# A change to a kernel

A Trainium2 kernel in raw Bass. Each change is traced through the code before it is run; then its result is given, and at the end why.

## The inputs

From the reference program:

~~~python
kernel_name = 'mk_hybrid_d2_jaxref_r8_eb51c3'
~~~

The reference program's inputs, by name, type and shape:

~~~text
L0_attn_a_x: float32 [4, 1024, 128]
L0_attn_a_Wq: float32 [128, 128]
L0_attn_a_Wk: float32 [128, 128]
L0_attn_a_Wv: float32 [128, 128]
L0_attn_b_Wq: float32 [128, 128]
L0_attn_b_Wk: float32 [128, 128]
L0_attn_b_Wv: float32 [128, 128]
L0_attn_b_Wff: float32 [128, 128]
L0_attn_b_bff: float32 [128]
L0_ffn_router_prob: float32 [4, 256, 4]
L0_ffn_norm_w: float32 [128]
L0_ffn_norm_b: float32 [128]
L0_ffn_q_w: float32 [128, 128]
L0_ffn_q_b: float32 [128]
L0_ffn_k_w: float32 [128, 128]
L0_ffn_k_b: float32 [128]
L0_ffn_v_w: float32 [128, 128]
L0_ffn_v_b: float32 [128]
L0_ffn_o_w: float32 [128, 128]
L0_ffn_o_b: float32 [128]
L1_attn_a_Wq: float32 [128, 1024]
L1_attn_a_bq: float32 [1024]
L1_attn_a_Wk: float32 [128, 1024]
L1_attn_a_bk: float32 [1024]
L1_attn_a_Wv: float32 [128, 1024]
L1_attn_a_bv: float32 [1024]
L1_attn_a_Wproj: float32 [1024, 128]
L1_attn_a_bproj: float32 [128]
L1_attn_a_wq_feat: float32 [64, 32]
L1_attn_a_wk_feat: float32 [64, 32]
L1_attn_b_Wq: float32 [128, 128]
L1_attn_b_Wk: float32 [128, 128]
L1_attn_b_Wv: float32 [128, 128]
L1_attn_b_Wg1: float32 [128, 16]
L1_attn_b_Wg2: float32 [16, 128]
L1_attn_b_bg2: float32 [128]
L1_attn_b_Wg: float32 [128, 128]
L1_attn_b_g_norm_w: float32 [8]
L1_attn_b_Wo: float32 [128, 128]
L1_ffn_router_ln_scale: float32 [128]
L1_ffn_router_ln_bias: float32 [128]
L1_ffn_router_w: float32 [8, 128]
L1_ffn_router_b: float32 [8]
L1_ffn_expert_ln_scale: float32 [8, 128]
L1_ffn_expert_ln_bias: float32 [8, 128]
L1_ffn_w1: float32 [8, 512, 128]
L1_ffn_b1: float32 [8, 512]
L1_ffn_w2: float32 [8, 128, 512]
L1_ffn_b2: float32 [8, 128]
~~~

## The kernel

This version passes the check below. Parts that the changes do not touch are left out, as marked.

~~~python
from contextlib import ExitStack
import concourse.bass as bass
from concourse import mybir
F32 = mybir.dt.float32
F32R = mybir.dt.float32r
BF16 = mybir.dt.bfloat16
ALU = mybir.AluOpType
ACT = mybir.ActivationFunctionType
AX = mybir.AxisListType.X
P = 128
D = 128
B = 4
T = 1024
TILES = T // P
NT = B * TILES
BANK = 512
MASKED = -1.0e30
LN_EPS = 1e-5
class Core:
    def __init__(self, nc, ctx):
        self.nc, self.ctx = nc, ctx
        self.x = ctx.enter_context(nc.sbuf_tensor("x_resident", [P, NT, D], F32))
        self.ident = ctx.enter_context(nc.sbuf_tensor("ident", [P, P], F32))
        self.ident_bf = ctx.enter_context(nc.sbuf_tensor("ident_bf", [P, P], BF16))
        self.minus_half = ctx.enter_context(nc.sbuf_tensor("minus_half", [P, 2 * TILES], F32))
        self.one = ctx.enter_context(nc.sbuf_tensor("one", [P, 1], F32))
        self.bank = ctx.enter_context(nc.psum_tensor("banks", [P, 8, BANK], F32))
        self.passed = nc.alloc_semaphore(name="passed")
        self.stage = ""
    def sem(self, name):
        return self.nc.alloc_semaphore(name=f"{self.stage}_{name}")
    def sbuf(self, stage_ctx, name, shape, dtype=F32):
        return stage_ctx.enter_context(self.nc.sbuf_tensor(f"{self.stage}_{name}", shape, dtype))
def wait_past(engine, semaphore, value):
    if not (isinstance(value, int) and value <= 0):
        engine.wait_ge(semaphore, value)
def wait_apart(core, engine, semaphore, value):
    engine.wait_ge(semaphore, value)
    engine.sem_inc(core.passed, 1)
def tile_at(x, tile):
    return x[:, bass.ds(tile, 1), :].rearrange("p o d -> p (o d)")
def load_stage(core, x_dram):
    nc = core.nc
    core.stage = "load"
# ... lines 45 to 66 left out
    core.stage = "store"
# ... lines 68 to 75 left out
class LayerNorm:
    STEPS = 2 * TILES
    def __init__(self, core, ctx, name="ln"):
        self.core = core
        self.stats = core.sbuf(ctx, f"{name}_stats", [P, TILES, 6])
        self.moments = core.sbuf(ctx, f"{name}_moments", [P, TILES, 2])
        self.rstd = core.sbuf(ctx, f"{name}_rstd", [P, TILES])
        self.padded = core.sbuf(ctx, f"{name}_padded", [P, TILES])
        self.steps = core.sem(f"{name}_steps")
        self.padded_ready = core.sem(f"{name}_padded_ready")
        self.scaled = core.sem(f"{name}_scaled")
    def moments_of(self, dve, it):
        before = it * self.STEPS
        for i in range(TILES):
            dve.bn_stats(self.stats[:, i, :], tile_at(self.core.x, it * TILES + i)).then_inc(self.steps, 1)
        wait_apart(self.core, dve, self.steps, before + TILES)
        for i in range(TILES):
            dve.bn_aggr(self.moments[:, i, :], self.stats[:, i, :]).then_inc(self.steps, 1)
    def rstd_of(self, pool, it):
        wait_apart(self.core, pool, self.steps, (it + 1) * self.STEPS)
        pool.tensor_scalar(self.padded[:], self.moments[:, :, 1], LN_EPS, None, ALU.add).then_inc(self.padded_ready, 1)
        pool.wait_ge(self.padded_ready, it + 1)
        pool.tensor_tensor(self.rstd[:], self.padded[:], self.core.minus_half[:, 0:TILES], ALU.pow).then_inc(self.scaled, 1)
def causal_stage(core, wq_t, wk_t, wv_t):
    nc, x, bank = core.nc, core.x, core.bank
    core.stage = "causal"
    scale = float(D) ** -0.5
    s_ = core.sem
    w_in, mask_made = s_("w_in"), s_("mask_made")
    normed, turned, ht_copied, projected, qkv_copied = (
        s_("normed"), s_("turned"), s_("ht_copied"), s_("projected"), s_("qkv_copied"))
    scored, masked, maxed, shifted, probs = s_("scored"), s_("masked"), s_("maxed"), s_("shifted"), s_("probs")
    p_turned, pt_copied, mixed, inverted, added = (
        s_("p_turned"), s_("pt_copied"), s_("mixed"), s_("inverted"), s_("added"))
    chunks = T // BANK
    groups = [(qt, g) for qt in range(TILES) for g in range(qt // 4 + 1)]
    NG = len(groups)
    with ExitStack() as ctx:
        sb = lambda name, shape, dtype=F32: core.sbuf(ctx, name, shape, dtype)
        ln = LayerNorm(core, ctx)
        wq, wk, wv = sb("wq", [P, D]), sb("wk", [P, D]), sb("wv", [P, D])
        above = sb("above", [P, P])
        h = sb("h", [P, TILES, D])
        h_t = sb("h_t", [P, T])
        q_t, k_t, v = sb("q_t", [P, T]), sb("k_t", [P, T]), sb("v", [P, TILES, D])
        top, shift, total, inverse = (sb("top", [P, TILES]), sb("shift", [P, TILES]), sb("total", [P, TILES]),
                                      sb("inverse", [P, TILES]))
# ... lines 123 to 140 left out
                def normalise(it):
                    dve.wait_ge(ln.scaled, it + 1)
                    wait_past(dve, turned, it * chunks)
                    for i in range(TILES):
                        dve.tensor_scalar(h[:, i, :], tile_at(x, it * TILES + i), ln.moments[:, i, 0:1],
                                          ln.rstd[:, i:i + 1], ALU.subtract, ALU.mult).then_inc(normed, 1)
# ... lines 147 to 276 left out
class Heads:
    GROUP = 4
    SLOTS = 3
    def __init__(self, core, ctx, name, heads, kind):
        nc = core.nc
        self.core, self.name, self.heads, self.kind = core, name, heads, kind
        self.width = D // heads
        self.groups = heads // self.GROUP
        self.total = B * self.groups
        self.pairs = [2, 1] if kind == F32R else [3, 2, 1]
        self.parts = len(self.pairs)
        self.rows = sum(self.pairs) * self.width
        self.span = min(n for n in (32, 64, 128) if n >= self.rows + 2)
        self.per_tile = min(2, P // self.span)
        self.slabs = self.GROUP // self.per_tile
        self.gw = self.GROUP * self.width
        shape = [self.total, self.slabs, self.per_tile, self.parts, self.width, T]
        dram_kind = F32 if kind == F32R else kind
        self.q_parts = nc.dram_tensor(f"{name}_q_parts", shape, dram_kind, kind="Internal").ap()
# ... lines 296 to 302 stand in the diff
        self.qk_in = [core.sem(f"qk_in{k}") for k in range(self.SLOTS)]
        self.parts_out = core.sem("parts_out")
        self.LOADS = self.per_tile * (self.parts + sum(self.pairs))
    def plain(self, ap):
        return ap.bitcast(F32) if self.kind == F32R else ap
    def rows_of(self, j, extra=0):
        base = j % self.per_tile * self.span
        return slice(base, base + self.rows + extra), j // self.per_tile
    def load(self, sp, n):
        k = n % self.SLOTS
        for h in range(self.per_tile):
            at = h * self.span
            for a, count in enumerate(self.pairs):
                end = at + count * self.width
                src = self.k_parts[n, :, h, 0:count].rearrange("s c e t -> (c e) s t")
                sp.dma_start(self.plain(self.k_stack[at:end, k]), src).then_inc(self.qk_in[k], 16)
                src = self.q_parts[n, :, h, a].rearrange("s e t -> e s t")
                for c in range(count):
                    rows = slice(at + c * self.width, at + (c + 1) * self.width)
                    sp.dma_start(self.plain(self.q_stack[rows, k]), src).then_inc(self.qk_in[k], 16)
                at = end
def experts(masked, lo, hi):
    if not masked:
        return [(lo, hi, D)]
    return [(2 * e, 2 * e + 2, D >> e) for e in range(lo // 2, hi // 2)]
def project_stage(core, hd, w, masked):
# ... lines 329 to 358 stand in the diff
                for tile, source in ((wq, w["q"]), (wk, w["k"]), (wv, w["v"])):
                    sp.dma_start(tile[:], source).then_inc(w_in, 16)
                sp.dma_start(out_bias[:], w["out_bias"].partition_broadcast(P)).then_inc(w_in, 16)
                if masked:
                    sp.dma_start(v_bias[:], w["v_bias"].partition_broadcast(P)).then_inc(w_in, 16)
                    for tile, source in ((q_bias, "q_bias"), (k_bias, "k_bias"), (norm_w, "norm_w"),
# ... lines 365 to 462 stand in the diff
                                vb = v_bias[:, g * hd.gw:(g + 1) * hd.gw].rearrange("p (j e) -> p j e", e=hd.width)
                                vb = vb.unsqueeze(1).broadcast_to([P, 4, hd.GROUP, hd.width])
# ... lines 465 to 543 stand in the diff
    s_ = core.sem
    G, W, T2 = hd.GROUP, hd.width, T // 2
    scale = float(D) ** -0.5
    LOADS, SLOTS, qk_in = hd.LOADS, hd.SLOTS, hd.qk_in
    q_stack, k_stack = hd.q_stack, hd.k_stack
# ... lines 549 to 551 left out
    shifted, probs, mixed, mix_copied, mix_turned, inverted, written = (
# ... lines 553 to 565 left out
    with ExitStack() as ctx:
        sb = lambda name, shape, dtype=F32: core.sbuf(ctx, name, shape, dtype)
# ... lines 568 to 574 left out
        with nc.Block() as block:
            @block.sync
            def _(sp):
                def shift_load(u):
                    qc = u % 2
                    sp.wait_ge(shift_copied, u + 1)
                    for part in range(2):
                        for h in range(hd.per_tile):
                            row = h * hd.span + hd.rows + part
                            heads = slice(part * G + h, part * G + G, hd.per_tile)
                            sp.dma_start(hd.plain(q_stack[row:row + 1, slot(u), :, qc * T2:(qc + 1) * T2]),
                                         hd.plain(shift_rows[heads, qc, :])).then_inc(shift_in, 16)
                sp.wait_ge(hd.parts_out, 32 * hd.parts * B)
                hd.load(sp, 2)
                for u in range(UNITS):
                    shift_load(u)
                    if u >= 2 and u % 2 == 0 and u // 2 + 2 < hd.total:
                        sp.wait_ge(shifted, u * ITEMS)
                        hd.load(sp, u // 2 + 2)
            @block.vector
            def _(dve):
# ... lines 596 to 600 left out
                def shifts(u):
# ... lines 602 to 605 left out
                    dve.tensor_scalar(shift[:, :, 0, :], top[:], -1.0, None, ALU.mult).then_inc(high_made, 1)
                    dve.wait_ge(high_made, u + 1)
                    dve.scalar_tensor_tensor(shift[:, :, 1, :], top[:], -1.0, shift[:, :, 0, :], ALU.mult,
                                             ALU.subtract).then_inc(shifts_made, 1)
                def write_mixed(u, at):
                    rows = bank[:, at, :].rearrange("p (i j r) -> p i j r", i=4, j=G)
                    dve.wait_ge(mix_turned, u + 1)
# ... lines 613 to 619 stand in the diff
                    maximum(0, m)
                shifts(0)
                for m in range(PAIRS // 2):
                    maximum(1, m)
# ... lines 624 to 635 left out
            def _(act):
                def exponential(u, kt, j):
                    n = 4 * kt + j
                    act.wait_ge(shifted, u * ITEMS + (n + 1))
                    if j == 0:
                        wait_past(act, mixed, u * TILES + (kt - 3))
                    act.activation(p[:, kt % 4, j, :], bank[:, ST + n % RING, :], ACT.Exp,
                                   scale=scale).then_inc(probs, 1)
                def copy_shifts(u):
                    act.wait_ge(shift_turned, u + 1)
                    wait_past(act, shift_in, (u - 1) * SHIFT_LOADS)
                    act.activation(shift_rows[:, u % 2, :], bank[0:8, special_place(u - 1) + 1, :],
                                   ACT.Copy).then_inc(shift_copied, 1)
                def copy_mix(u):
                    act.wait_ge(mixed, (u + 1) * TILES)
                    wait_past(act, mix_turned, u)
                    act.activation(mix[:], bank[:, MIX, :], ACT.Copy).then_inc(mix_copied, 1)
                copy_shifts(0)
                act.wait_ge(hd.parts_out, 32 * hd.parts * B)
                for u in range(UNITS):
                    for kt in range(TILES):
                        for j in range(G):
                            exponential(u, kt, j)
                            if kt == 0 and j == 3 and u:
                                copy_mix(u - 1)
                            if kt == 5 and j == 1 and u + 1 < UNITS:
# ... lines 662 to 664 left out
            def _(pe):
# ... lines 666 to 706 left out
                def mix_values(u, kt, c):
# ... lines 708 to 711 left out
                    cols = slice(c * P * 2, (c + 1) * P * 2)
# ... lines 713 to 756 left out
def turns(engine, count, turn):
    turn(0, True, False)
    with engine.Fori(1, count - 1) as it:
        turn(it, False, False)
    turn(count - 1, False, True)
def output_stage(core, hd, masked):
    nc, x, bank = core.nc, core.x, core.bank
# ... lines 764 to 813 stand in the diff
        project_stage(core, hd, w, masked)
        attend_stage(core, hd)
        output_stage(core, hd, masked)
class Front:
    def __init__(self, core, ctx, second_eps=None, spare=0):
        self.core, self.second_eps = core, second_eps
        self.ln = LayerNorm(core, ctx)
        self.h = core.sbuf(ctx, "h", [P, TILES, D + spare])
        self.h_t = core.sbuf(ctx, "h_t", [P, T])
        self.normed, self.turned, self.copied = core.sem("normed"), core.sem("turned"), core.sem("ht_copied")
        if second_eps is not None:
            self.second, self.both = core.sbuf(ctx, "second", [P, TILES]), core.sbuf(ctx, "both", [P, TILES])
            self.small = core.sem("small")
# ... lines 827 to 829 left out
    def normalise(self, dve, it):
        ln = self.ln
        if self.second_eps is None:
            dve.wait_ge(ln.scaled, it + 1)
            rstd = ln.rstd
        else:
            dve.wait_ge(self.small, (it + 1) * 5)
            rstd = self.both
        dve.wait_ge(self.turned, it * 2)
        for i in range(TILES):
            dve.tensor_scalar(self.h[:, i, 0:D], tile_at(self.core.x, it * TILES + i), ln.moments[:, i, 0:1],
                              rstd[:, i:i + 1], ALU.subtract, ALU.mult).then_inc(self.normed, 1)
    def on_gpsimd(self, pool, it):
        ln = self.ln
# ... lines 844 to 846 left out
        second, small, base = self.second, self.small, it * 5
# ... lines 848 to 871 left out
def kernel_attention_stage(core, w):
    nc, x, bank = core.nc, core.x, core.bank
    core.stage = "lin"
    s_ = core.sem
    H, DH, F, HT = 16, 64, 32, 4
    w_in, filled, made = s_("w_in"), s_("filled"), s_("made")
    prepared, prep_copied = s_("prepared"), s_("prep_copied")
    featured, q_ready, biased, k_ready = s_("featured"), s_("q_ready"), s_("biased"), s_("k_ready")
# ... lines 880 to 883 left out
    projected, added, residual, tiles_added = s_("projected"), s_("added"), s_("residual"), s_("tiles_added")
    with ExitStack() as ctx:
        sb = lambda name, shape, dtype=F32: core.sbuf(ctx, name, shape, dtype)
        front = Front(core, ctx, spare=1)
        wq, wk, wv, wo = (sb(n, [DH, H, D]) for n in ("wq", "wk", "wv", "wo"))
        fq, fk = sb("fq", [DH, F]), sb("fk", [DH, F])
        bq, bk, bv = sb("bq", [DH, H]), sb("bk", [DH, H]), sb("bv", [DH, H])
        out_bias = sb("out_bias", [P, D])
# ... lines 892 to 895 left out
        ones = sb("ones", [P, 1])
# ... lines 897 to 924 left out
                def turn(it, first, last):
                    if not last:
                        front.on_gpsimd(pool, it + 1)
                    pool.wait_ge(front.normed, (it + 1) * TILES)
                    for i in range(TILES):
                        row = tile_at(x, it * TILES + i)
                        pool.tensor_tensor(row, row, out_bias[:], ALU.add).then_inc(residual, 1)
# ... lines 932 to 1004 left out
                def turn(it, first, last):
                    wait_past(act, projected, it * 2)
                    for n in range(8):
                        t, c = n // 2, n % 2
                        act.wait_ge(featured, it * 16 + (n + 1))
                        act.activation(q_f[:, t, c * BANK:(c + 1) * BANK], bank[:, 2 + n % 2, :], ACT.Exp,
                                       bias=bias_q[:, t:t + 1]).then_inc(q_ready, 1)
                    for i in range(TILES):
                        act.wait_ge(biased, it * TILES + (i + 1))
                        act.activation(k_f[:, i, :], k_raw[:, i % 2, :], ACT.Exp).then_inc(k_ready, 1)
                    if not last:
                        front.on_scalar(act, it + 1)
# ... lines 1017 to 1110 left out
class Mixture:
    GROUPS, PER = 4, EXPERTS // 4
    def __init__(self, core, ctx, name):
        nc = core.nc
        self.core, self.name = core, name
        core.stage = name
        sb = lambda n, shape, dtype=F32: core.sbuf(ctx, n, shape, dtype)
        self.w1 = [sb(f"w1_{part}", [P, EXPERTS, HIDDEN], F32R) for part in ("high", "low")]
        self.w2 = [sb(f"w2_{part}", [P, EXPERTS * HC, D], F32R) for part in ("high", "low")]
        self.raw_w1 = sb("raw_w1", [P, EXPERTS, HIDDEN])
        self.b1, self.raw_b1 = sb("b1_folded", [P, EXPERTS * HC]), sb("raw_b1", [P, EXPERTS * HC])
        self.scale, self.shift, self.b2 = sb("scale", [P, EXPERTS]), sb("shift", [P, EXPERTS]), sb("b2", [P, EXPERTS])
        self.x_parts = [sb(f"x_{part}", [P, T], F32R) for part in ("high0", "low0", "high1", "low1")]
        self.gates_t = nc.dram_tensor(f"{name}_gates_t", [EXPERTS, B * T], F32, kind="Internal").ap()
def mixture_layer(core, name, w):
    nc, x, bank = core.nc, core.x, core.bank
    E = EXPERTS
    CHUNKS, STEPS, LAG, RING, GATES = B * T // BANK, EXPERTS * HC, 5, 8, 4
# ... lines 1129 to 1135 left out
        core.stage = mx.name + "_r"
        s_ = core.sem
        w_in, small_in, mask_made, prep, prep_mm, widened = (
            s_("w_in"), s_("small_in"), s_("mask_made"), s_("prep"), s_("prep_mm"), s_("widened"))
# ... lines 1140 to 1146 left out
        hidden, active, high_cut, cut, met = s_("hidden"), s_("active"), s_("high_cut"), s_("cut"), s_("met")
        gated, summed, turned, added = s_("gated"), s_("summed"), s_("turned"), s_("added")
        sb = lambda name, shape, dtype=F32: core.sbuf(ctx, name, shape, dtype)
        core.stage = mx.name + "_f"
        front = Front(core, ctx, second_eps=ROUTER_EPS)
        core.stage = mx.name + "_r"
        wr, wr_scaled, scale, shift = sb("wr", [P, E]), sb("wr_scaled", [P, E]), sb("scale", [P, 1]), sb("shift", [P, 1])
        shift_wide = sb("shift_wide", [P, P])
        router_b, bias = sb("router_b", [P, E]), sb("bias", [P, E])
# ... lines 1156 to 1161 left out
        core.stage = mx.name + "_e"
# ... lines 1163 to 1166 left out
        part, total = sb("part", [P, BANK]), sb("total", [P, 2, BANK])
# ... lines 1168 to 1175 left out
                for tile, source in ((mx.scale, w["scale"]), (mx.shift, w["shift"]), (mx.raw_b1, w["b1"]),
                                     (mx.b2, w["b2"])):
# ... lines 1178 to 1373 left out
                def cut_high(n):
                    act.wait_ge(active, n + 1)
                    wait_past(act, met, n - RING + 1)
                    act.activation(h_parts[0][:, n % RING, :], h[:, n % RING, :], ACT.Copy).then_inc(high_cut, 1)
# ... lines 1378 to 1487 left out
    nc, x, bank = core.nc, core.x, core.bank
    core.stage = "rec"
    s_ = core.sem
    H, DH, RANK, PAIRS, UNITS = 16, 8, 16, 8, 16
    NORM, GATE_SCALE, Q_SCALE = 1e-5, 1.0 / 16.0, float(DH) ** -0.5
    w_in, filled, made, folded, fold_copied = s_("w_in"), s_("filled"), s_("made"), s_("folded"), s_("fold_copied")
    projected, proj_copied, gate_steps, gate_min, cut, rest_cut = (
        s_("projected"), s_("proj_copied"), s_("gate_steps"), s_("gate_min"), s_("cut"), s_("rest_cut"))
    gates_out, silu_ready = s_("gates_out"), s_("silu_ready")
    decay_spread, v_spread, k_spread, q_spread = s_("decay_spread"), s_("v_spread"), s_("k_spread"), s_("q_spread")
    decay_copied, v_copied, outer, scanned, read = (
        s_("decay_copied"), s_("v_copied"), s_("outer"), s_("scanned"), s_("read"))
    gathered, got, turned, squared, meaned, root_taken, root_steps, normed_out, silued = (
        s_("gathered"), s_("got"), s_("o_turned"), s_("squared"), s_("meaned"), s_("root_taken"), s_("root_steps"),
        s_("normed_out"), s_("silued"))
    DECAY, VALUE, KEY, QUERY, GATHERED, TAIL = 0, 1, 2, 4, 6, 7
    ORDER = (3, 0, 1, 2)
    y_turned, y_copied, out_done, added = s_("y_turned"), s_("y_copied"), s_("out_done"), s_("added")
    with ExitStack() as ctx:
        sb = lambda name, shape, dtype=F32: core.sbuf(ctx, name, shape, dtype)
        front = Front(core, ctx)
        wq, wk, wv, wg, wo = (sb(n, [P, D]) for n in ("wq", "wk", "wv", "wg", "wo"))
# ... lines 1510 to 1514 left out
        base = [sb(n, [P, T]) for n in ("q_t", "k_t", "v_t", "z_t")]
        size, floor, decay = sb("size", [P, T]), sb("floor", [P, T]), sb("decay", [P, T])
        high = [sb(f"{n}_high", [P, T], F32R) for n in ("q", "k", "v", "decay")]
# ... lines 1518 to 1881 left out
~~~

## The check

Each version is built for the chip and then run in the instruction-level simulator with its race detector on. The run must end, and the outputs must be finite and agree with the reference within bounds. A version can fail by a data race, a semaphore race, a deadlock, NaN or inf, wrong values, a read of memory that it has not written, or a refusal by the build. The simulator fills memory that was never written with NaN and refuses most reads of bytes that still belong to an earlier tile. The race detector takes semaphore waits and drains, with what follows from them, as order. Queue order serves between TensorE's matmuls and transposes, except in the row-tile case below; on another engine it does not order a compute instruction's write after an earlier compute instruction's read, whatever the distance. It also counts as data races, when nothing orders them, two engines on one PSUM bank and 32-partition quadrant, reads included; two matmuls from different row tiles of one tiling mode into one bank and quadrant; and two Pool instructions in which different Q7 cores both read or both write the same 16 partitions, the cores being counted from each operand's start partition. A wait on an engine's compute instruction covers its earlier compute instructions. Most reads of SBUF or PSUM bytes last written under another tensor's name are refused, padding included.

## Change 1, to the kernel above

~~~diff
--- before.py
+++ after.py
@@ -296,7 +296,7 @@
         self.k_parts = nc.dram_tensor(f"{name}_k_parts", shape, dram_kind, kind="Internal").ap()
         core.stage = name
         self.values = core.sbuf(ctx, "values", [P, self.total, TILES, self.GROUP * 32])
-        self.mixed = core.sbuf(ctx, "mixed", [P, self.total, TILES, self.gw])
+        self.mixed = core.sbuf(ctx, "mixed", [P, B, TILES, D])
         self.q_stack = core.sbuf(ctx, "q_stack", [P, self.SLOTS, self.slabs, T], kind)
         self.k_stack = core.sbuf(ctx, "k_stack", [P, self.SLOTS, self.slabs, T], kind)
         self.wo, self.wo_in = core.sbuf(ctx, "wo", [P, D]), core.sem("wo_in")
@@ -329,30 +329,36 @@
     nc, x, bank = core.nc, core.x, core.bank
     core.stage = hd.name + "_p"
     s_ = core.sem
-    w_in, pads_set = s_("w_in"), s_("pads_set")
-    normed, residual = s_("normed"), s_("residual")
-    turned, ht_copied, projected, qk_copied, v_copied = (
-        s_("turned"), s_("ht_copied"), s_("projected"), s_("qk_copied"), s_("v_copied"))
-    cut, ones_set, parts_out = s_("cut"), s_("ones_set"), hd.parts_out
+    w_in, counted, factored, both_made, grow_made = (
+        s_("w_in"), s_("counted"), s_("factored"), s_("both_made"), s_("grow_made"))
+    normed, grown, biased, pads_set, ones_set = (
+        s_("normed"), s_("grown"), s_("biased"), s_("pads_set"), s_("ones_set"))
+    turned, ht_copied, projected, v_copied = s_("turned"), s_("ht_copied"), s_("projected"), s_("v_copied")
+    high_cut, rest_cut, second_cut, last_cut, parts_out = (
+        s_("high_cut"), s_("rest_cut"), s_("second_cut"), s_("last_cut"), hd.parts_out)
     chunks = T // BANK
     NW = len(w) - 1
+    STATS = 2 * TILES
+    FACTORS = 10 if masked else 2
+    last_sem = last_cut if hd.parts == 3 else rest_cut
+    LASTS = 1 if hd.parts == 3 else 2
     with ExitStack() as ctx:
         sb = lambda name, shape, dtype=F32: core.sbuf(ctx, name, shape, dtype)
-        ln = LayerNorm(core, ctx)
+        stats, moments = sb("stats", [P, B, TILES, 6]), sb("moments", [P, B, TILES, 2])
+        padded, rstd = sb("padded", [P, B, TILES]), sb("rstd", [P, B, TILES])
         wq, wk, wv = sb("wq", [P, D]), sb("wk", [P, D]), sb("wv", [P, D])
         out_bias = sb("out_bias", [P, D])
         if masked:
             q_bias, k_bias, norm_w, norm_b = (sb(n, [P, 1]) for n in ("q_bias", "k_bias", "norm_w", "norm_b"))
             v_bias = sb("v_bias", [P, D])
-            second, both = sb("second", [P, TILES]), sb("both", [P, TILES])
-            small = s_("small")
-            first = sb("first", [P, TILES, D])
-        h = sb("h", [P, TILES, D])
-        h_t = sb("h_t", [P, T])
-        q_t, k_t = sb("q_t", [P, T]), sb("k_t", [P, T])
+            second, both = sb("second", [P, B, TILES]), sb("both", [P, B, TILES])
+            grow, fall = sb("grow", [P, B, TILES]), sb("fall", [P, B, TILES])
+        h = sb("h", [P, 2, TILES, D])
+        h_t = sb("h_t", [P, 2, T])
+        parts = [sb(n, [P, 2, hd.parts, T], hd.kind) for n in ("q_cut", "k_cut")]
         rest = sb("rest", [P, 2, T]) if hd.parts == 3 else None
-        parts = [sb("q_cut", [P, hd.parts, T], hd.kind), sb("k_cut", [P, hd.parts, T], hd.kind)]
-        CUTS = 2 * hd.parts - 2
+        def cols(c):
+            return slice(c * BANK, (c + 1) * BANK)
         with nc.Block() as block:
             @block.sync
             def _(sp):
@@ -365,98 +371,104 @@
                                          (norm_b, "norm_b")):
                         sp.dma_start(tile[:], w[source].rearrange("(d o) -> d o", o=1)).then_inc(w_in, 16)
                 sp.dma_start(hd.wo[:], w["o"]).then_inc(hd.wo_in, 16)
-                def store(it):
+                def store(b):
                     for n, dram in enumerate((hd.q_parts, hd.k_parts)):
-                        sp.wait_ge(cut, (it * 2 + (n + 1)) * CUTS)
+                        sp.wait_ge(last_sem, (2 * b + n + 1) * LASTS)
                         for part in range(hd.parts):
-                            dst = dram[bass.ds(it * hd.groups, hd.groups), :, :, part].rearrange(
+                            dst = dram[b * hd.groups:(b + 1) * hd.groups, :, :, part].rearrange(
                                 "g s h e t -> (g s h) e t")
-                            sp.dma_start(dst, hd.plain(parts[n][:, part, :])).then_inc(parts_out, 16)
+                            sp.dma_start(dst, hd.plain(parts[n][:, b % 2, part, :])).then_inc(parts_out, 16)
                 store(0)
+                store(1)
                 sp.wait_ge(ones_set, hd.SLOTS)
                 sp.wait_ge(parts_out, 32 * hd.parts)
                 for n in range(2):
                     hd.load(sp, n)
-                with sp.Fori(1, B) as it:
-                    store(it)
+                for b in range(2, B):
+                    store(b)
             @block.gpsimd
             def _(pool):
-                def factors(it):
-                    ln.rstd_of(pool, it)
-                    if masked:
-                        base = it * 5
-                        pool.wait_ge(ln.scaled, it + 1)
-                        pool.tensor_tensor(second[:], ln.rstd[:], ln.rstd[:], ALU.mult).then_inc(small, 1)
-                        pool.wait_ge(small, base + 1)
-                        pool.tensor_tensor(second[:], second[:], ln.moments[:, :, 1], ALU.mult).then_inc(small, 1)
-                        wait_apart(core, pool, small, base + 2)
-                        pool.tensor_scalar(second[:], second[:], LN_EPS, None, ALU.add).then_inc(small, 1)
-                        pool.wait_ge(small, base + 3)
-                        pool.tensor_tensor(second[:], second[:], core.minus_half[:, 0:TILES], ALU.pow).then_inc(small, 1)
-                        pool.wait_ge(small, base + 4)
-                        pool.tensor_tensor(both[:], second[:], ln.rstd[:], ALU.mult).then_inc(small, 1)
-                def residuals(it):
-                    pool.wait_ge(normed, (it + 1) * TILES * (2 if masked else 1))
-                    for i in range(TILES):
-                        row = tile_at(x, it * TILES + i)
-                        if masked:
-                            pool.tensor_tensor(row, row, first[:, i, :], ALU.add).then_inc(residual, 1)
-                    if masked:
-                        wait_apart(core, pool, residual, it * 2 * TILES + TILES)
+                def factors(b):
+                    done = b * FACTORS
+                    power = core.minus_half[:, 0:TILES]
+                    pool.wait_ge(counted, (b + 1) * STATS)
+                    pool.tensor_scalar(padded[:, b], moments[:, b, :, 1], LN_EPS, None, ALU.add).then_inc(factored, 1)
+                    pool.wait_ge(factored, done + 1)
+                    pool.tensor_tensor(rstd[:, b], padded[:, b], power, ALU.pow).then_inc(factored, 1)
+                    if not masked:
+                        return
+                    pool.wait_ge(factored, done + 2)
+                    pool.tensor_tensor(second[:, b], rstd[:, b], rstd[:, b], ALU.mult).then_inc(factored, 1)
+                    pool.wait_ge(factored, done + 3)
+                    pool.tensor_tensor(second[:, b], second[:, b], moments[:, b, :, 1], ALU.mult).then_inc(factored, 1)
+                    pool.wait_ge(factored, done + 4)
+                    pool.tensor_scalar(second[:, b], second[:, b], LN_EPS, None, ALU.add).then_inc(factored, 1)
+                    pool.wait_ge(factored, done + 5)
+                    pool.tensor_tensor(second[:, b], second[:, b], power, ALU.pow).then_inc(factored, 1)
+                    pool.wait_ge(factored, done + 6)
+                    pool.tensor_tensor(both[:, b], second[:, b], rstd[:, b], ALU.mult).then_inc(factored, 1)
+                    pool.tensor_tensor(fall[:, b], moments[:, b, :, 0], rstd[:, b], ALU.mult).then_inc(factored, 1)
+                    pool.tensor_scalar(grow[:, b], rstd[:, b], 1.0, None, ALU.add).then_inc(factored, 1)
+                    pool.wait_ge(factored, done + 8)
+                    pool.tensor_scalar(fall[:, b], fall[:, b], -1.0, None, ALU.mult).then_inc(factored, 1)
+                def add_bias(b):
+                    pool.wait_ge(*((grown, (b + 1) * TILES) if masked else (normed, (b + 1) * TILES)))
                     for i in range(TILES):
                         m = experts(masked, 0, TILES)[i // 2][2] if masked else D
-                        row = tile_at(x, it * TILES + i)[:, 0:m]
-                        pool.tensor_tensor(row, row, out_bias[:, 0:m], ALU.add).then_inc(residual, 1)
-                per_sequence = TILES * (2 if masked else 1)
-                factors(0)
-                wait_apart(core, pool, normed, per_sequence)
-                factors(1)
+                        row = x[:, b * TILES + i, 0:m]
+                        pool.tensor_tensor(row, row, out_bias[:, 0:m], ALU.add).then_inc(biased, 1)
+                for b in range(B):
+                    factors(b)
                 pool.wait_ge(w_in, 16 * NW)
-                residuals(0)
-                with pool.Fori(1, B - 1) as it:
-                    residuals(it)
-                    factors(it + 1)
-                residuals(B - 1)
-                pool.wait_ge(residual, B * TILES * (2 if masked else 1))
+                for b in range(B):
+                    add_bias(b)
+                pool.wait_ge(biased, B * TILES)
             @block.vector
             def _(dve):
-                def normalise(it):
-                    if masked:
-                        dve.wait_ge(small, (it + 1) * 5)
-                        wait_past(dve, residual, it * 2 * TILES)
-                    else:
-                        dve.wait_ge(ln.scaled, it + 1)
-                    wait_past(dve, turned, it * chunks)
-                    rstd = both if masked else ln.rstd
+                def moments_of(b):
                     for i in range(TILES):
-                        dve.tensor_scalar(h[:, i, :], tile_at(x, it * TILES + i), ln.moments[:, i, 0:1],
-                                          rstd[:, i:i + 1], ALU.subtract, ALU.mult).then_inc(normed, 1)
-                    if masked:
-                        for i in range(TILES):
-                            dve.tensor_scalar(first[:, i, :], tile_at(x, it * TILES + i), ln.moments[:, i, 0:1],
-                                              ln.rstd[:, i:i + 1], ALU.subtract, ALU.mult).then_inc(normed, 1)
-                def cut_parts(it, n, whole):
-                    done = (it * 2 + n) * CUTS
-                    dve.wait_ge(qk_copied, it * 4 + 2 * (n + 1))
-                    wait_past(dve, parts_out, it * 32 * hd.parts)
-                    dve.tensor_copy(parts[n][:, 0, :], whole[:]).then_inc(cut, 1)
-                    dve.wait_ge(cut, done + 1)
-                    if hd.parts == 2:
-                        dve.tensor_tensor(parts[n][:, 1, :], whole[:], hd.plain(parts[n][:, 0, :]),
-                                          ALU.subtract).then_inc(cut, 1)
-                        return
-                    dve.tensor_tensor(rest[:, n, :], whole[:], parts[n][:, 0, :], ALU.subtract).then_inc(cut, 1)
-                    dve.wait_ge(cut, done + 2)
-                    dve.tensor_copy(parts[n][:, 1, :], rest[:, n, :]).then_inc(cut, 1)
-                    dve.wait_ge(cut, done + 3)
-                    dve.tensor_tensor(parts[n][:, 2, :], rest[:, n, :], parts[n][:, 1, :],
-                                      ALU.subtract).then_inc(cut, 1)
-                def store_values(it):
+                        dve.bn_stats(stats[:, b, i, :], x[:, b * TILES + i, :]).then_inc(counted, 1)
+                    dve.wait_ge(counted, b * STATS + TILES)
+                    for i in range(TILES):
+                        dve.bn_aggr(moments[:, b, i, :], stats[:, b, i, :]).then_inc(counted, 1)
+                def normalise(b):
+                    dve.wait_ge(counted, (b + 1) * STATS)
+                    dve.wait_ge(factored, b * FACTORS + (7 if masked else 2))
+                    wait_past(dve, turned, (b - 1) * chunks)
+                    factor = both if masked else rstd
+                    for i in range(TILES):
+                        dve.tensor_scalar(h[:, b % 2, i, :], x[:, b * TILES + i, :], moments[:, b, i, 0:1],
+                                          factor[:, b, i:i + 1], ALU.subtract, ALU.mult).then_inc(normed, 1)
+                def cut_rest(b, n):
+                    for c in range(chunks):
+                        done = 4 * b + 2 * n + c
+                        dve.wait_ge(high_cut, done + 1)
+                        high = hd.plain(parts[n][:, b % 2, 0, cols(c)])
+                        whole = bank[:, 2 + 2 * n + c, :]
+                        if hd.parts == 2:
+                            wait_past(dve, parts_out, (b - 1) * 32 * hd.parts)
+                            dst = parts[n][:, b % 2, 1, cols(c)]
+                        else:
+                            wait_past(dve, last_cut, 2 * b + n - 1)
+                            wait_past(dve, second_cut, 2 * b + n - 1)
+                            dst = rest[:, n, cols(c)]
+                        if masked:
+                            bias = (q_bias, k_bias)[n]
+                            dve.scalar_tensor_tensor(dst, whole, bias[:], high, ALU.add,
+                                                     ALU.subtract).then_inc(rest_cut, 1)
+                        else:
+                            dve.tensor_tensor(dst, whole, high, ALU.subtract).then_inc(rest_cut, 1)
+                def cut_last(b, n):
+                    dve.wait_ge(second_cut, 2 * b + n + 1)
+                    wait_past(dve, parts_out, (b - 1) * 32 * hd.parts)
+                    dve.tensor_tensor(parts[n][:, b % 2, 2, :], rest[:, n, :], parts[n][:, b % 2, 1, :],
+                                      ALU.subtract).then_inc(last_cut, 1)
+                def store_values(b):
                     for c in range(2):
-                        dve.wait_ge(projected, it * 6 + (5 + c))
+                        dve.wait_ge(projected, b * 6 + (5 + c))
                         for g in range(hd.groups):
-                            dst = hd.values[:, bass.ds(it * hd.groups + g, 1), 4 * c:4 * c + 4, :].rearrange(
-                                "p o i (j r) -> p (o i) j r", r=32)[:, :, :, 0:hd.width]
+                            dst = hd.values[:, b * hd.groups + g, 4 * c:4 * c + 4, :].rearrange(
+                                "p i (j r) -> p i j r", r=32)[:, :, :, 0:hd.width]
                             src = bank[:, 6 + c, :].rearrange("p (i g j e) -> p g i j e", g=hd.groups, j=hd.GROUP,
                                                               e=hd.width)[:, g]
                             if masked:
@@ -465,79 +477,110 @@
                                 dve.tensor_tensor(dst, src, vb, ALU.add).then_inc(v_copied, 1)
                             else:
                                 dve.tensor_copy(dst, src).then_inc(v_copied, 1)
-                def turn(it, first_turn, last_turn):
-                    if first_turn:
-                        ln.moments_of(dve, 0)
-                        normalise(0)
-                    if not last_turn:
-                        dve.wait_ge(normed, (it + 1) * TILES * (2 if masked else 1))
-                        ln.moments_of(dve, it + 1)
-                    cut_parts(it, 0, q_t)
-                    if not last_turn:
-                        normalise(it + 1)
-                    cut_parts(it, 1, k_t)
-                    if first_turn:
-                        dve.wait_ge(w_in, 16 * NW)
-                    store_values(it)
-                turns(dve, B, turn)
+                moments_of(0)
+                moments_of(1)
+                normalise(0)
+                moments_of(2)
+                moments_of(3)
+                normalise(1)
+                dve.wait_ge(w_in, 16 * NW)
+                for b in range(B):
+                    cut_rest(b, 0)
+                    cut_rest(b, 1)
+                    if hd.parts == 3:
+                        cut_last(b, 0)
+                    if b + 2 < B:
+                        normalise(b + 2)
+                    store_values(b)
+                    if hd.parts == 3:
+                        cut_last(b, 1)
             @block.scalar
             def _(act):
                 def ones(dst, shape):
                     source = core.ident[:, 0:1].unsqueeze(2).broadcast_to([P] + shape)
                     return act.activation(dst, source, ACT.Identity, bias=core.one[:], scale=0.0)
-                for k in range(hd.SLOTS):
-                    ones(hd.k_stack[:, k], [hd.slabs, T]).then_inc(ones_set, 1)
-                act.wait_ge(w_in, 16 * NW)
-                with act.Fori(0, B) as it:
-                    act.wait_ge(projected, it * 6)
+                def copy_turned(b):
                     for c in range(chunks):
-                        act.wait_ge(turned, it * chunks + (c + 1))
-                        dst = h_t[:, c * BANK:(c + 1) * BANK]
+                        act.wait_ge(turned, b * chunks + (c + 1))
+                        wait_past(act, projected, (b - 1) * 6)
+                        dst = h_t[:, b % 2, cols(c)]
                         if masked:
                             act.activation(dst, bank[:, c, :], ACT.Identity, bias=norm_b[:],
                                            scale=norm_w[:]).then_inc(ht_copied, 1)
                         else:
                             act.activation(dst, bank[:, c, :], ACT.Copy).then_inc(ht_copied, 1)
-                    act.wait_ge(cut, it * 2 * CUTS)
-                    for n, whole in enumerate((q_t, k_t)):
-                        for c in range(chunks):
-                            act.wait_ge(projected, it * 6 + (2 * n + c + 1))
-                            dst = whole[:, c * BANK:(c + 1) * BANK]
-                            if masked:
-                                act.activation(dst, bank[:, 2 + 2 * n + c, :], ACT.Identity,
-                                               bias=(q_bias, k_bias)[n][:]).then_inc(qk_copied, 1)
-                            else:
-                                act.activation(dst, bank[:, 2 + 2 * n + c, :], ACT.Copy).then_inc(qk_copied, 1)
-                    pads = hd.values[:, bass.ds(it * hd.groups, hd.groups)].rearrange(
+                def grow_rows(b):
+                    act.wait_ge(factored, (b + 1) * FACTORS)
+                    act.wait_ge(normed, (b + 1) * TILES)
+                    for i in range(TILES):
+                        row = x[:, b * TILES + i, :]
+                        act.activation(row, row, ACT.Identity, bias=fall[:, b, i:i + 1],
+                                       scale=grow[:, b, i:i + 1]).then_inc(grown, 1)
+                def cut_high(b, n):
+                    wait_past(act, parts_out, (b - 1) * 32 * hd.parts)
+                    for c in range(chunks):
+                        act.wait_ge(projected, b * 6 + (2 * n + c + 1))
+                        dst, src = parts[n][:, b % 2, 0, cols(c)], bank[:, 2 + 2 * n + c, :]
+                        if masked:
+                            act.activation(dst, src, ACT.Identity, bias=(q_bias, k_bias)[n][:]).then_inc(high_cut, 1)
+                        else:
+                            act.activation(dst, src, ACT.Copy).then_inc(high_cut, 1)
+                def cut_second(b, n):
+                    act.wait_ge(rest_cut, 4 * b + 2 * n + 2)
+                    act.activation(parts[n][:, b % 2, 1, :], rest[:, n, :], ACT.Copy).then_inc(second_cut, 1)
+                def fill_pads(b):
+                    pads = hd.values[:, b * hd.groups:(b + 1) * hd.groups].rearrange(
                         "p g i (j r) -> p (g i j) r", r=32)[:, :, hd.width:32]
                     ones(pads, [hd.groups * TILES * hd.GROUP, 32 - hd.width]).then_inc(pads_set, 1)
+                for k in range(hd.SLOTS):
+                    ones(hd.k_stack[:, k], [hd.slabs, T]).then_inc(ones_set, 1)
+                act.wait_ge(w_in, 16 * NW)
+                copy_turned(0)
+                copy_turned(1)
+                for b in range(B):
+                    if masked:
+                        grow_rows(b)
+                    for n in range(2):
+                        cut_high(b, n)
+                    if hd.parts == 3:
+                        cut_second(b, 0)
+                    if b + 2 < B:
+                        copy_turned(b + 2)
+                    if hd.parts == 3:
+                        cut_second(b, 1)
+                    fill_pads(b)
             @block.tensor
             def _(pe):
-                pe.wait_ge(w_in, 16 * NW)
-                with pe.Fori(0, B) as it:
+                def turn(b):
                     for c in range(chunks):
-                        if masked:
-                            pe.wait_ge(normed, it * 2 * TILES + 4 * (c + 1))
-                        else:
-                            pe.wait_ge(normed, it * TILES + 4 * (c + 1))
+                        pe.wait_ge(normed, b * TILES + 4 * (c + 1))
+                        wait_past(pe, ht_copied, (b - 1) * chunks + c + 1)
                         for i in range(4):
-                            last = pe.transpose(bank[:, c, i * P:(i + 1) * P], h[:, 4 * c + i, :], core.ident[:])
+                            last = pe.transpose(bank[:, c, i * P:(i + 1) * P], h[:, b % 2, 4 * c + i, :], core.ident[:])
                         last.then_inc(turned, 1)
-                    pe.wait_ge(ht_copied, it * chunks + chunks)
-                    pe.wait_ge(qk_copied, it * 4)
+                def project(b):
+                    pe.wait_ge(ht_copied, (b + 1) * chunks)
                     for n, weight in enumerate((wq, wk)):
                         for c in range(chunks):
+                            wait_past(pe, rest_cut, 4 * (b - 1) + 2 * n + c + 1)
                             for lo, hi, m in experts(masked, 4 * c, 4 * c + 4):
                                 last = pe.matmul(bank[:, 2 + 2 * n + c, (lo - 4 * c) * P:(hi - 4 * c) * P],
-                                                 weight[0:m, :], h_t[0:m, lo * P:hi * P], start=True, stop=True)
+                                                 weight[0:m, :], h_t[0:m, b % 2, lo * P:hi * P], start=True, stop=True)
                             last.then_inc(projected, 1)
-                    pe.wait_ge(v_copied, it * 2 * hd.groups)
                     for c in range(2):
+                        wait_past(pe, v_copied, (2 * (b - 1) + c + 1) * hd.groups)
                         for lo, hi, m in experts(masked, 4 * c, 4 * c + 4):
                             for t in range(lo, hi):
                                 last = pe.matmul(bank[:, 6 + c, (t - 4 * c) * P:(t - 4 * c + 1) * P],
-                                                 h_t[0:m, t * P:(t + 1) * P], wv[0:m, :], start=True, stop=True)
+                                                 h_t[0:m, b % 2, t * P:(t + 1) * P], wv[0:m, :], start=True, stop=True)
                         last.then_inc(projected, 1)
+                pe.wait_ge(w_in, 16 * NW)
+                turn(0)
+                turn(1)
+                for b in range(B):
+                    project(b)
+                    if b + 2 < B:
+                        turn(b + 2)
 def attend_stage(core, hd):
     nc, bank = core.nc, core.bank
     core.stage = hd.name + "_a"
@@ -613,7 +656,9 @@
                     wait_past(dve, written, u)
                     dve.reciprocal(inverse[:], rows[:, :, :, W]).then_inc(inverted, 1)
                     dve.wait_ge(inverted, u + 1)
-                    dst = hd.mixed[:, u // 2, u % 2 * 4:u % 2 * 4 + 4, :].rearrange("p i (j e) -> p i j e", e=W)
+                    b, g = u // 2 // hd.groups, u // 2 % hd.groups
+                    dst = hd.mixed[:, b, u % 2 * 4:u % 2 * 4 + 4, g * hd.gw:(g + 1) * hd.gw].rearrange(
+                        "p i (j e) -> p i j e", e=W)
                     dve.tensor_tensor(dst, rows[:, :, :, 0:W], inverse[:].unsqueeze(3).broadcast_to([P, 4, G, W]),
                                       ALU.mult).then_inc(written, 1)
                 for m in range(PAIRS):
@@ -764,50 +809,52 @@
     core.stage = hd.name + "_o"
     s_ = core.sem
     wo = hd.wo
-    staged, turned, copied, projected, added = (
-        s_("staged"), s_("turned"), s_("copied"), s_("projected"), s_("added"))
+    turned, copied, projected, added = s_("turned"), s_("copied"), s_("projected"), s_("added")
+    ADDS = len(experts(masked, 0, 4))
     with ExitStack() as ctx:
-        sb = lambda name, shape, dtype=F32: core.sbuf(ctx, name, shape, dtype)
-        m_, m_t = sb("m", [P, TILES, D]), sb("m_t", [P, T])
+        m_t = core.sbuf(ctx, "m_t", [P, 2, T])
         with nc.Block() as block:
             @block.vector
             def _(dve):
-                with dve.Fori(0, B) as it:
-                    dve.wait_ge(turned, it * 2)
-                    for g in range(hd.groups):
-                        src = hd.mixed[:, bass.ds(it * hd.groups + g, 1)].rearrange("p o i c -> p (o i) c")
-                        dve.tensor_copy(m_[:, :, g * hd.gw:(g + 1) * hd.gw], src).then_inc(staged, 1)
+                for b in range(B):
                     for c in range(2):
-                        dve.wait_ge(projected, it * 2 + (c + 1))
+                        dve.wait_ge(projected, b * 2 + (c + 1))
                         for lo, hi, m in experts(masked, 4 * c, 4 * c + 4):
-                            row = x[:, bass.ds(it * TILES + lo, hi - lo), 0:m]
-                            src = bank[:, 4 + c, (lo - 4 * c) * P:(hi - 4 * c) * P].rearrange(
+                            row = x[:, b * TILES + lo:b * TILES + hi, 0:m]
+                            src = bank[:, 4 + b % 2 * 2 + c, (lo - 4 * c) * P:(hi - 4 * c) * P].rearrange(
                                 "p (i d) -> p i d", d=D)[:, :, 0:m]
                             dve.tensor_tensor(row, row, src, ALU.add).then_inc(added, 1)
             @block.scalar
             def _(act):
-                with act.Fori(0, B) as it:
+                for b in range(B):
                     for c in range(2):
-                        act.wait_ge(turned, it * 2 + (c + 1))
-                        act.wait_ge(projected, it * 2)
-                        act.activation(m_t[:, c * BANK:(c + 1) * BANK], bank[:, c, :], ACT.Copy).then_inc(copied, 1)
+                        act.wait_ge(turned, b * 2 + (c + 1))
+                        wait_past(act, projected, (b - 1) * 2)
+                        act.activation(m_t[:, b % 2, c * BANK:(c + 1) * BANK], bank[:, b % 2 * 2 + c, :],
+                                       ACT.Copy).then_inc(copied, 1)
             @block.tensor
             def _(pe):
+                def turn(b):
+                    for c in range(2):
+                        wait_past(pe, copied, (b - 2) * 2 + c + 1)
+                        for i in range(4):
+                            last = pe.transpose(bank[:, b % 2 * 2 + c, i * P:(i + 1) * P], hd.mixed[:, b, 4 * c + i, :],
+                                                core.ident[:])
+                        last.then_inc(turned, 1)
                 pe.wait_ge(hd.wo_in, 16)
-                with pe.Fori(0, B) as it:
-                    pe.wait_ge(staged, (it + 1) * hd.groups)
+                turn(0)
+                turn(1)
+                for b in range(B):
                     for c in range(2):
-                        for i in range(4):
-                            last = pe.transpose(bank[:, c, i * P:(i + 1) * P], m_[:, 4 * c + i, :], core.ident[:])
-                        last.then_inc(turned, 1)
-                    pe.wait_ge(added, it * len(experts(masked, 0, TILES)) * (1 if masked else 2))
-                    for c in range(2):
-                        pe.wait_ge(copied, it * 2 + (c + 1))
+                        pe.wait_ge(copied, b * 2 + (c + 1))
+                        wait_past(pe, added, ((b - 2) * 2 + c + 1) * ADDS)
                         for lo, hi, m in experts(masked, 4 * c, 4 * c + 4):
                             for t in range(lo, hi):
-                                last = pe.matmul(bank[:, 4 + c, (t - 4 * c) * P:(t - 4 * c) * P + m],
-                                                 m_t[0:m, t * P:(t + 1) * P], wo[0:m, 0:m], start=True, stop=True)
+                                last = pe.matmul(bank[:, 4 + b % 2 * 2 + c, (t - 4 * c) * P:(t - 4 * c) * P + m],
+                                                 m_t[0:m, b % 2, t * P:(t + 1) * P], wo[0:m, 0:m], start=True, stop=True)
                         last.then_inc(projected, 1)
+                    if b + 2 < B:
+                        turn(b + 2)
 def heads_layer(core, name, heads, w, masked, kind):
     with ExitStack() as ctx:
         hd = Heads(core, ctx, name, heads, kind)
~~~

### Trace

1. The diff, hunk by hunk.
   - `Heads.mixed` becomes `[P, B, TILES, D]`.
   - The `project_stage` declarations get per-sequence statistics, two-deep `h`, `h_t` and `parts`, and new semaphores. `q_t`, `k_t` and `first` go.
   - sync: `store(b)` with `parts[n][:, b % 2]`; `store(1)` now stands before `sp.wait_ge(parts_out, 32 * hd.parts)`.
   - gpsimd: `factors` for all b, then `add_bias`, on `factored` and `biased`.
   - vector: `moments_of`, `normalise`, `cut_rest`, `cut_last`, `store_values`.
   - scalar: `copy_turned`, `grow_rows`, `cut_high`, `cut_second`, `fill_pads`.
   - tensor: `turn` on banks 0-1, `project` on banks 2-7.
   - attend: the destination in `mixed` changes.
   - output: `m_t` two deep, banks 0-7, no staging.

2. `mixed`. With gw = 4·D/heads and groups = heads/4, groups·gw = 128 = D, so the size stays 16 KiB per partition. For unit u, pair index u//2 = b·groups + g, and the destination is columns g·gw to (g+1)·gw. The output transpose reads `hd.mixed[:, b, 4 * c + i, :]`, all of it written by then. Layout agrees.

3. Space. For F32R with 16 heads: values 64, mixed 16, two stacks 48 together, x 16, new h 8, h_t 8, parts 32 KiB, and about 5 KiB of small tiles. That is near 197 KiB of roughly 208. With 4 heads, the stacks are 96 and values 16, so the sum is similar. It fits with more than 5 KiB to spare.

4. Counts on gpsimd. `counted` gains 8 + 8 = 16 = STATS per b. For masked, `factored` goes padded 1, rstd 2, square 3, product 4, eps 5, pow 6, both 7, fall 8, grow 9, negated fall 10 = FACTORS. Does the negation read a finished `fall`? `pool.wait_ge(factored, done + 8)` covers it. The vector engine waits for done + 7, the `both` product. All operands start at partition 0, so each Q7 core keeps its own 16 partitions.

5. x in place. `grow_rows` computes x·(1 + rstd) − mean·rstd, which is x plus the first norm. It waits `normed, (b + 1) * TILES`, after `bn_stats` and `normalise` of the same rows. `add_bias` waits `grown`, or `normed` when not masked. No open reader remains.

6. PE and PSUM. `turn(2)` refills banks 0-1 after `ht_copied` 3 and 4, that is (b−1)·2+c+1, the copies of sequence 1. `project(1)` overwrites bank 2+2n+c after `rest_cut` 2n+c+1, and that instruction followed `high_cut`, so both readers are done. Banks 6-7 wait for `v_copied` (c+1)·groups. The ACT and DVE reads of one q/k bank are separated by `high_cut, done + 1`. `h_t[0]` is rewritten only after `projected` 6.

7. `rest` with three parts. `cut_rest(1, 0)` waits `last_cut` 1 and `second_cut` 1, the users of `rest[:, 0]` in sequence 0. `cut_rest(1, 1)` waits 2 and 2. Those close it.

8. Deadlock? ACT reaches `copy_turned(2)` after `cut_second(0, 0)`. It needs `turn(2)`, which needs `normalise(2)`, which stands after `cut_last(0, 0)`, which needs only `second_cut` 1, already issued. `normalise(2)` needs `turned` 2, from `turn(0)`. `store_values(0)` needs `project(0)`, before `turn(2)`. No cycle. Pool computes all factors before any bias, and those depend only on moments.

9. `parts_out`. Each store adds 2 tensors · parts · 16 = 32·parts. With parts = 2, store(0) gives 64 and store(1) another 64. The old code called `store(0)`, then waited for 32·parts with nothing else issued; later cuts also waited `parts_out, it * 32 * hd.parts`, so one sequence's stores landed before the next began. Now `store(1)` is issued before that wait. Does anything hold store(1) until store(0) has landed? It waits only `last_sem` ≥ (2+0+1)·LASTS. The cuts of b = 1 use `wait_past(..., parts_out, (b - 1) * 32 * hd.parts)` with value 0, which emits nothing. Their buffer is half 1, so nothing else waits on the DMAs either.

10. So up to eight DMAs (parts = 2) share one semaphore, with a possible 128. `sp.wait_ge(parts_out, 64)` can be met by, say, 48 from store(0) plus 16 from store(1). The Trainium skill, on DMA, states that completion is not FIFO per issuing engine and that two DMAs in flight on one semaphore can fill each other's count; being issued on one queue is no order.

11. What follows the wait: `hd.load(sp, 0)` and `hd.load(sp, 1)` read `k_parts` and `q_parts`, for 4 heads sequences 0 and 1, for 8 or more heads sequence 0. The intended proof that store(0) landed is missing. `cut_high(2, n)` on ACT has the same doubt: it waits `parts_out` 32·parts before overwriting `parts[n][:, 0, 0]`, while store(1) may supply part of the count. With hd.groups == 1, `load(sp, 1)` reads sequence 1's DRAM under a wait for only 32·parts, whereas its stores bring the total to 64·parts. The head counts are in left-out lines, so that case stays conditional.

12. Output stage. `turn(2)` waits `copied` c+1, matmuls of b = 2 wait `added` (c+1)·ADDS, with ADDS 2 masked or 1 otherwise, matching the DVE increments per c. `m_t[0]` is rewritten after `projected` 2. Clean.

13. Weighing. Arithmetic, banks and engine semaphores close. The ambiguous `parts_out` wait is independent of values and exists on every schedule as an unordered pair of increment sources. The data overlap in DRAM or `parts` is its consequence. The forecast is a semaphore race at `parts_out`, with a data race as the alternative report.

Verdict before the run: it fails with a semaphore race (chance of passing: 12 in 100).

### Result

The version failed with a semaphore race.

~~~text
SemaphoreRace: SP (I-1091) waits for semaphore $108 nested1_parts_out >= 64, which can be met by SP (I-1078) (incremented it to 16), SP (I-1079) (incremented it to 32), SP (I-1081) (incremented it to 48), SP (I-1082) (incremented it to 64) and also by SP (I-1084) (incremented it to 80), SP (I-1085) (incremented it to 96), SP (I-1087) (incremented it to 112), SP (I-1088) (incremented it to 128): on hardware the wait may pass after either.
~~~

## Trying a fix

Step 10 found it: SP's wait for 64 on nested1_parts_out means store(0)'s I-1078, I-1079, I-1081 and I-1082, yet store(1)'s I-1084 to I-1088 count too. The cuts' waits share the flaw, so each store must start only after all earlier stores land.

~~~diff
--- before.py
+++ after.py
@@ -373,4 +373,5 @@
                 sp.dma_start(hd.wo[:], w["o"]).then_inc(hd.wo_in, 16)
                 def store(b):
+                    wait_past(sp, parts_out, b * 32 * hd.parts)
                     for n, dram in enumerate((hd.q_parts, hd.k_parts)):
                         sp.wait_ge(last_sem, (2 * b + n + 1) * LASTS)
~~~

With the new wait, increments of store(b) follow every increment of sequences 0 to b - 1. The waits for 64 and 128 in the cuts, and SP's wait before the loads, then have one meaning. No semaphore or space is added, and store(0) waits for nothing. No cycle arises, since an issued store depends on nothing later. The main risk is a second fault in left-out attend lines or the rewritten stages, hidden until now. Chance of passing: 79 in 100.

The patched version passed the check.

The pass confirms that ordering the stores closes the reported race; the patched version was not run on a chip. The patch cures the fault with more order than needed, giving up the overlap of consecutive stores. "Each store must start only after all earlier stores land" is too strong: their counts need only be kept apart. "store(0) waits for nothing" is false: it waits for `last_sem`; only the new wait is absent.

## Why change 1 failed

The rule behind the message is that increments which a wait does not count must be ordered after the wait or after those it counts; after the change nothing gave store(1)'s increments either order. Before the change, `store(0)` alone preceded SP's wait, and each later cut waited for `it * 32 * hd.parts`, so one sequence's increments were complete before the next store.

A chip would be harmed. The Trainium skill, on DMA, says two DMAs in flight on one semaphore can fill each other's count and reports stale data, so `hd.load` could read `q_parts` or `k_parts` before they land. No chip run is shown.

The trace in hindsight. The trace's forecast was right; steps 9 and 10 decided it, and their counts of 64 per store, eight DMAs and 128 hold.

Step 9 is false in one detail: "It waits only `last_sem` ≥ (2+0+1)·LASTS". That is the first tensor's wait; the second waits for (2+1+1)·LASTS, so with LASTS = 2 the values are 6 and 8. Neither orders store(1) after store(0).

Step 11 rightly extended the ambiguity to `cut_high(2, n)`, which the patched version also closes. Its doubt for `hd.groups == 1` rested on left-out head counts. The patched version may still run `hd.load(sp, 1)` before store(1) has landed, and it passed, so the checked shapes do not show that fault; in a one-group shape it would remain. The same pass settles the bank and deadlock checks for the simulator.

To carry over. When a change double-buffers DMA stores and issues the second before waiting for the first, list every DMA increment that may be in flight at each wait on their shared semaphore. Increments that the wait does not count must be ordered after it or after those it counts: for instance, let each store wait for the earlier ones, or give each buffer half its own semaphore.
